# A change to a kernel

A Trainium2 kernel in raw Bass. Each change is traced through the code before it is run; then its result is given, and at the end why.

## The inputs

The reference program's inputs, by name, type and shape:

~~~text
L0_attn_x: float32 [8, 1024, 512]
L0_attn_Wq: float32 [512, 512]
L0_attn_bq: float32 [512]
L0_attn_Wk: float32 [512, 512]
L0_attn_bk: float32 [512]
L0_attn_Wv: float32 [512, 512]
L0_attn_bv: float32 [512]
L0_attn_Wo: float32 [512, 512]
L0_attn_bo: float32 [512]
L0_ffn_fast_b: float32 [16, 16]
L0_ffn_w_fc: float32 [2048, 512]
L0_ffn_w_proj: float32 [512, 2048]
L0_ffn_u: float32 [2048, 16]
L0_ffn_v: float32 [16, 512]
L0_ffn_gate: float32 []
~~~

## The kernel

This version passes the check below. Parts that the changes do not touch are left out, as marked.

~~~python
from contextlib import ExitStack
import concourse.bass as bass
from concourse import mybir
P = 128
BATCH, SEQ, D = 8, 1024, 512
HEADS, HD = 16, 32
HIDDEN, RANK = 2048, 16
WINDOW = 256
STEP = 256
TILES = STEP // P
PER_SEQ = SEQ // STEP
NSTEP = BATCH * PER_SEQ
KD = D // P
KH = HIDDEN // P
GROUP = P // HD
NGROUP = HEADS // GROUP
SLOTS = NGROUP * TILES * GROUP
NKC = WINDOW // P + 1
WIN = NKC * P
RING = 2 * STEP
ST = 3 * HD
HALF = GROUP * TILES // 2
KAPPA = 2.0 ** 15
QK_BITS = 11
LR = 6 * RANK
EXP_LN_SET = "natural_log_exp_and_others"
EPS = 1e-5
XS = 2.0 ** 11
NEG = -1e38
F32, F16, BF16, U32 = mybir.dt.float32, mybir.dt.float16, mybir.dt.bfloat16, mybir.dt.uint32
ALU, ACT, AX = mybir.AluOpType, mybir.ActivationFunctionType, mybir.AxisListType
NAT_SLOT, XT_SLOT = {22: 0}, {39: 0}
A_STATS, STAT_OUT, STAT_IN = {36: 0, 38: 1}, {41: 0}, {44: 0}
A_NORM, A_SPLIT = {46: 0, 48: 1}, {50: 0, 52: 1}
QK_SLOT = {25: (0, 0), 29: (0, 1), 31: (1, 0), 33: (1, 1), 39: (2, 0), 41: (2, 1), 47: (3, 0), 49: (3, 1)}
V_SLOT = {35: (0, 0), 37: (0, 1), 43: (1, 0), 45: (1, 1)}
STACK_SLOT = {21: 0, 29: 1, 37: 2, 44: 3}
XR_SLOT = {19: 0, 20: 1}
WO_SLOT = {18: (0, 0), 19: (0, 1), 21: (1, 0), 23: (1, 1)}
Y_NORM, B_STATS, B_NORM = {23: 0, 27: 1}, {26: 0, 30: 1}, {28: 0, 32: 1}
Z_SLOT = {40: 0}
FF1_SLOT = {44 + 2 * m: m for m in range(8)}
FF2_PIECES = 4
FF2_SLOT = {59: (0, 0), 60: (0, 1), 62: (0, 2), 64: (0, 3), 66: (1, 0), 68: (1, 1), 70: (1, 2), 74: (1, 3)}
PIECES = 8
QK_EARLY = ({25: (0, 0), 26: (0, 1), 27: (1, 0), 28: (1, 1), 29: (2, 0), 30: (2, 1), 64: (3, 0), 65: (3, 1)},
            {39: (0, 0), 40: (0, 1), 41: (1, 0), 42: (1, 1), 43: (2, 0), 44: (2, 1), 45: (3, 0), 46: (3, 1)})
# ... lines 48 to 55 stand in the diff
LAG_T, LAG_TEXP, LAG_MASK, LAG_PV, LAG_OT_HI, LAG_OT_LO = 12, 13, 14, 16, 17, 18
def need(eng, sem, value):
    if isinstance(value, int) and value <= 0:
        return
    eng.wait_ge(sem, value)
def settled_wait(eng, consts, sem, value):
    if not isinstance(value, int):
        value = eng.to_reg(value)
    eng.wait_ge(consts, 1)
    eng.wait_ge(sem, value)
class Iteration:
    def __init__(self, t, p):
        self.t, self.p = t, p
    def has(self, k):
        return not isinstance(self.t, int) or 0 <= self.t + k < NSTEP
    def step(self, k):
        return self.t + k, (self.p + k) % PER_SEQ
def run_iterations(eng, body):
    for t in range(BEGIN, NSTEP + DRAIN):
        body(Iteration(t, t % PER_SEQ))
def due(it, table, slot, lag, base, early=None, late=0):
    for back in range(3):
        if it.has(base - back):
            t, p = it.step(base - back)
            at = slot - lag + back * SLOTS
            entry = early[t].get(at - late) if early and t < 2 else table.get(at)
            if entry is not None:
                yield t, p, entry
def prologue(it, table, slot, lag):
    entry = table.get((it.t - BEGIN) * SLOTS + slot - lag)
    if entry is not None:
        yield entry
def lagged(it, slot, lag):
    j = slot - lag
    back = 0 if j >= 0 else 1
    return (it.has(-back), *it.step(-back), j + back * SLOTS)
def block_of(j):
    return j // (TILES * GROUP), j // GROUP % TILES, j % GROUP
def tile_of(p, i):
    hg, half, r = i // (2 * GROUP), i // GROUP % 2, i % GROUP
    if p:
        return hg, half, r, i
    return (hg, half, r, hg * GROUP + r) if half else None
def tiles_before(t, p):
    return t * 28 - (0, 12, 8, 4)[p]
def tiles_through(t, p, hg):
    if isinstance(t, int) and t < 0:
        return 0
    return tiles_before(t, p) + tile_of(p, 2 * GROUP * hg + 2 * GROUP - 1)[3] + 1
def group_of(tile):
    seq, n = divmod(tile, 112)
    p, n = (0, 2 * n) if n < 16 else (1 + (n - 16) // 32, (n - 16) % 32)
    return (seq * PER_SEQ + p) * NGROUP + n // (2 * GROUP)
def key_chunks(p, qc):
    c = p * TILES + qc
    return [(i, c - NKC + 1 + i) for i in range(NKC) if c - NKC + 1 + i >= 0]
def steps(nc, A, W, out):
    with ExitStack() as ctx:
        def sb(name, shape, dt):
# ... lines 115 to 142 left out
        x1 = sb("x1", [P, 2, TILES, D], F32)
        x2T = sb("x2T", [P, 2, KD, STEP], F16)
        z_h, z_m, z6 = (sb(n, [LR, STEP], BF16) for n in ("z_h", "z_m", "z6"))
        z_r = sb("z_r", [LR, STEP], F32)
        r32, sq32 = sb("r32", [P, 2, 2 * STEP], F32), sb("sq32", [P, 2, 2 * STEP], F32)
        r2 = sb("r2", [P, 2, KH, STEP], F16)
        yc = yb
        lnst = sb("lnst", [P, 4, 6], F32)
        lnmv = sb("lnmv", [P, 4, 2], F32)
        lnve = sb("lnve", [P, 4, 1], F32)
        lnrs = sb("lnrs", [P, 4, 2], F32)
        rows_hop = nc.dram_tensor("rows_hop", (2, STEP, 2), F32, kind="Internal").ap()
        x2_hop = nc.dram_tensor("x2_hop", (2, TILES, P, D), F32, kind="Internal").ap()
        qk_hop = nc.dram_tensor("qk_hop", (NGROUP, P, 4 * STEP), F16, kind="Internal").ap()
        Sb = [bank("S0"), bank("S1")]
        Tb, Ob = bank("Tb"), bank("Ob")
        Fb = [bank("F0"), bank("F1")]
        Ab, Cb = bank("Ab"), bank("Cb")
        t1w = W["t1"][:].rearrange("p m k n -> p (m k n)").bitcast(F32)
        t2w = W["t2"][:].rearrange("p a b -> p (a b)").bitcast(F32)
        w_raw = [b[:, h * 4 * D:(h + 1) * 4 * D] for b in (t1w, t2w) for h in range(2)]
        r2w = r2[:].rearrange("p a m n -> p (a m n)")
        PTw = PT[:].rearrange("p t b n -> p (t b n)")
        r2_raw = [r2w.bitcast(F32)[:, h * 4 * D:(h + 1) * 4 * D] for h in range(2)]
        f_raw = [PTw[:, 0:4 * D], PTw[:, 4 * D:8 * D], r2_raw[0], r2_raw[1], r2_raw[0], r2_raw[1], r2_raw[0], r2_raw[1]]
        f_junk = V[:, 6:8].rearrange("p c d -> p (c d)").bitcast(F16)
        f_masks = [b[:].rearrange("p a n -> p (a n)").bitcast(F16).rearrange("p (h w n) -> p h w n", h=2, w=2)[:, h]
                   for b in (sq32, r32) for h in range(2)]
        u_stack = V[:, 4:6].rearrange("p c d -> p (c d)").bitcast(BF16).rearrange("p (m c) -> p m c", m=KH)
        def carve(tile, widths):
            flat, at, out = tile, 0, []
            for w in widths:
                out.append(flat[:, at:at + w])
                at += w
            return out
        u_in, u_sc, u_r, u_part, vp, vsq, idb, idn = carve(
            x1[:].rearrange("p a i d -> p (a i d)"),
            (KH * RANK, KH * RANK, KH * RANK, 3 * KH * RANK // 2, KD * LR, KD * RANK, P // 2, P // 2))
        idb, idn = idb.bitcast(BF16), idn.bitcast(F16)
        u_in, u_sc, u_r = (b.rearrange("p (m r) -> p m r", m=KH) for b in (u_in, u_sc, u_r))
        u_part = u_part.bitcast(BF16).rearrange("p (g m r) -> p g m r", g=3, m=KH)
        vp, vsq = vp.rearrange("p (k c) -> p k c", k=KD), vsq.rearrange("p (k c) -> p k c", k=KD)
        (v_in, idf, idh, fbT, fb6, bqk, gate, red, redA, bnd, p2, inv, vss, pow_in, pow_ex, pow_out, g23, usq, s1, s2p, s2,
         h1, h2, fac, s2c, sW) = carve(
            yb[:].rearrange("p i d -> p (i d)"), (D, P, P // 2, RANK, LR, 2 * KD, 1, 9, 9, 9, 9, 9, 2, 2, 2, 2, 2, KH, KH, 4 * KD,
                                                  KD, 2 * KH, 2 * KD, KH, KD, 4))
        v_in, fbT, fb6 = v_in[0:RANK], fbT[0:RANK], fb6[0:RANK]
        idh = idh.bitcast(F16)
        bqk = bqk.rearrange("p (w c) -> p w c", w=2)
        h1, h2 = h1.rearrange("p (s m) -> p s m", s=2), h2.rearrange("p (s m) -> p s m", s=2)
        x_raw = xa[:].rearrange("p i d -> p (i d)").rearrange("p (k n) -> p k n", k=KD)
        x_first = V[:, 4:8].rearrange("p (t i) d -> p t i d", t=2)
        x_bank = (Tb, Ob)
        def natural_of(t):
            return x_first[:, t] if t < 2 else xa
        def split_source(t, i):
            return x_bank[i][:, :].rearrange("p (k n) -> p k n", k=KD) if t < 2 else x_raw[:, :, i * P:(i + 1) * P]
        def turned_of(t):
            return OT if t == 1 else xT
# ... lines 202 to 208 stand in the diff
            xr_in0 xr_in1 y_st y_mv y_ve y_rs y_n x1_done b_st b_mv b_ve b_rs b_xn b_turned x2_out0 x2_out1 x2_in0 x2_in1 b_xh b_xl
            C_full C_free z_hi z_r1 z_mid z_done F_full0 F_full1 F_free0 F_free1 r2_hi r2_sq r2_lo
            c_st c_mv c_ve c_rs c_n c_out stored0 stored1""".split()
        M = {n: sem(n) for n in names}
        column_bank = (Fb[0], Fb[0], Fb[0], Ob, Cb)
        def x2_blocks(part, i):
            return x2T[:, part, :, i * P:(i + 1) * P].rearrange("p k (a j) -> p k a j", a=GROUP)
        def landed(i):
            return r32[:, i].rearrange("p (a k j) -> p k a j", a=GROUP, k=KD)
        def w_part(w, a):
            return W["w"][:, w, :, a].rearrange("p c k n -> p c (k n)")
        NA = 6
        NC = 3
        NF = 5
        def qk_pos(t, hg):
            return hg if t < 2 else (0, 1, 3, 5)[hg]
        def v_pos(t, i):
            return 4 + i if t < 2 else (2, 4)[i]
        def a_bank(t, pos):
            return Cb if t < 2 and pos % 2 else Ab
        def a_freed(t, pos):
            t, pos = divmod(t * NA + pos, NA)
            for i in range(TILES):
                if pos == v_pos(t, i):
                    return M["V_free"], t * TILES + i + 1
            for hg in range(NGROUP):
                if pos == qk_pos(t, hg):
                    return M["Q_free"], t * NGROUP + hg + 1
        def a_wait(pe, t, pos):
            if t == 2 and pos == 0:
                pe.wait_ge(M["Q_free"], t * NGROUP)
                pe.wait_ge(M["V_free"], t * TILES)
            elif t or pos > 1:
                need(pe, *a_freed(t, pos - (2 if t < 2 else 1)))
        def xrow(ap, t, i):
            if isinstance(t, int):
                r0 = t * STEP + i * P
                return ap[r0:r0 + P, :]
            return ap[bass.ds(t * STEP + i * P, P), :]
        block = ctx.enter_context(nc.Block())
# ... lines 249 to 258 stand in the diff
            def rows_out(t):
                sp.wait_ge(M["a_rs"], t + 1)
                need(sp, M["stat_in"], (t - 3) * 16)
                sp.dma_start(rows_hop[t % 2].rearrange("(i p) c -> p i c", p=P), amv[:, t % 2]).then_inc(M["stat_out"], 16)
            def rows_in(t):
                sp.wait_ge(M["stat_out"], (t - 1) * 16)
                need(sp, M["a_xn"], (t - 2) * TILES)
                src = rows_hop[t % 2].rearrange("(o s) c -> o (s c)", o=1).to_broadcast([P, 2 * STEP])
                sp.dma_start(xrows[:].rearrange("p s c -> p (s c)"), src).then_inc(M["stat_in"], 16)
            def x2_out(t, i):
                sp.wait_ge(M["b_turned"], t * TILES + i + 1)
                need(sp, M[f"x2_in{i}"], (t - 1) * 16)
                hop = x2_hop[t % 2, i].rearrange("(b i) (a n) -> a i b n", b=GROUP, a=GROUP)
                for a in range(GROUP):
                    sp.dma_start(hop[a], sq32[a * HD:(a + 1) * HD, i].rearrange("p (b n) -> p b n", b=GROUP)
                                 ).then_inc(M[f"x2_out{i}"], 16)
            def x2_in(t, i):
                sp.wait_ge(M[f"x2_out{i}"], (t + 1) * GROUP * 16)
                need(sp, M["r2_lo"], t * (KH // 2) - 1 + i if t else 0)
                sp.dma_start(r32[:, i], x2_hop[t % 2, i]).then_inc(M[f"x2_in{i}"], 16)
            def weights():
                def load_weight(w):
                    sp.dma_start(w_raw[w], A[("Wq", "Wk", "Wv", "Wo")[w]]).then_inc(M[f"w_in{w}"], 16)
                load_natural(0)
                load_weight(0)
                for k, name in enumerate(("bq", "bk")):
                    sp.dma_start(bqk[:, k, :], A[name]).then_inc(M["small0"], 16)
                load_weight(1)
                load_natural(1)
                load_weight(2)
                sp.dma_start(W["bv"][:], A["bv"].rearrange("(a d) -> a d", a=1).to_broadcast([P, D])).then_inc(M["small1"], 16)
                sp.dma_start(W["bo"][:], A["bo"].rearrange("(a d) -> a d", a=1).to_broadcast([P, D])).then_inc(M["small1"], 16)
                sp.dma_start(u_in, A["u"].rearrange("(m p) r -> p m r", p=P)).then_inc(M["small1"], 16)
                sp.dma_start(v_in, A["v"]).then_inc(M["small1"], 16)
# ... lines 293 to 298 stand in the diff
                    sp.wait_ge(M["key_rows"], 3)
                sp.wait_ge(M["shift_turned"], n + 1)
                need(sp, M["T_full"], tiles_through(t - 1, (p - 1) % PER_SEQ, hg))
                rows = turned[ST:ST + 2 * GROUP].rearrange("p (o a) n -> p o (a n)", o=1)
                sp.dma_start(QK3[ST:ST + 2 * GROUP, hg * GROUP:(hg + 1) * GROUP, 0, :],
                             rows.to_broadcast([2 * GROUP, GROUP, STEP])).then_inc(M["shift_done"], 16)
            def stage(t, hg):
                sp.wait_ge(M["qk_hi_done"], t * NGROUP + hg + 1)
                sp.wait_ge(M["qk_lo_done"], t * NGROUP + hg + 1)
                need(sp, M[f"stacked{hg}"], t * 6 * 16)
                sp.dma_start(qk_hop[hg], qkp[:, hg % 2].rearrange("p w a n -> p (w a n)")).then_inc(M[f"qk_out{hg}"], 16)
            def stack(t, p, hg):
                ring = 1 + p % (RING // STEP)
                sp.wait_ge(M[f"qk_out{hg}"], (t + 1) * 16)
                need(sp, M["T_full"], tiles_through(t - 1, (p - 1) % PER_SEQ, hg))
                pieces = qk_hop[hg].rearrange("(r i) (j n) -> i r j n", r=GROUP, n=STEP)
                for term, parts_of in enumerate(((0, 2), (0, 3), (1, 2))):
                    for block, j in zip((0, ring), parts_of):
                        sp.dma_start(QK3[term * HD:(term + 1) * HD, hg * GROUP:(hg + 1) * GROUP, block, :],
                                     pieces[:, :, j]).then_inc(M[f"stacked{hg}"], 16)
            def body(it):
                for s in range(SLOTS):
                    ok, t, p, j = lagged(it, s, LAG_SHIFT)
                    if ok and j % 8 == 7:
                        place_shift(t, p, j // 8)
                    for t, p, _ in due(it, STAT_IN, s, 0, 3):
                        if t > 1:
                            rows_in(t)
                    for t, p, _ in due(it, STAT_OUT, s, 0, 3):
                        if t > 1:
                            rows_out(t)
                    for t, p, i in due(it, B_NORM, s, 3, -1):
                        x2_in(t, i)
                    for t, p, i in due(it, B_NORM, s, 1, -1):
                        x2_out(t, i)
                    for t, p, _ in due(it, XT_SLOT, s, 0, 3):
# ... lines 335 to 341 stand in the diff
                    for t, p, (hg, w) in due(it, QK_SLOT, s, 4, 2, QK_EARLY, 3):
                        if w == 1:
                            stage(t, hg)
                    for t, p, hg in due(it, STACK_SLOT, s, 0, 1):
                        if t > 0:
                            stack(t, p, hg)
                    for t, p, (i, piece) in due(it, FF2_SLOT, s, 6, -1):
                        if piece == FF2_PIECES - 1:
                            sp.wait_ge(M["c_out"], t * TILES + i + 1)
                            sp.dma_start(xrow(out, t, i), yc[:, i, :]).then_inc(M[f"stored{i}"], 16)
                    for t, p, i in due(it, XR_SLOT, s, 0, -1):
                        if t == 0:
                            sp.wait_ge(M["u_block"], 2)
                        need(sp, M["c_out"], (t - 2) * TILES + i + 1)
                        sp.dma_start(x1[:, p % 2, i, :], xrow(A["x"], t, i)).then_inc(M[f"xr_in{i}"], 16)
            weights()
            run_iterations(sp, body)
            for i in range(TILES):
                sp.wait_ge(M[f"stored{i}"], 16 * NSTEP)
        @block.tensor
        def _(pe):
            def turn_columns(k, cols):
                pe.wait_ge(M["col_max"], k + 1)
                need(pe, M["max_read"], k)
                if k == 3:
                    pe.wait_ge(M["a_xl"], 2 * TILES)
                for j, c in enumerate(cols):
                    mm = pe.transpose(column_bank[k][:, j * P:(j + 1) * P], c.to_broadcast([P, P]), idf)
                mm.then_inc(M["turned_max"], 1)
            def turn_x(t, i):
                pe.wait_ge(M["a_nat"], t * TILES + i + 1)
                need(pe, M["a_xl"], t * TILES)
                for k in range(KD):
                    mm = pe.transpose(x_bank[i][:, k * P:(k + 1) * P], x_first[:, t, i, k * P:(k + 1) * P], idf)
                mm.then_inc(M["x_block"], 1)
            def weights():
                pe.wait_ge(M["pool_ready"], 2)
                turn_columns(0, [red[:, 0:1]])
                for i in range(TILES):
                    turn_x(0, i)
                turn_columns(1, [red[:, c:c + 1] for c in range(1, 4)])
            def turn_piece(n, q):
                g = 4 * n + q
                pe.wait_ge(M["f_mask"], g + 1)
                if g == 0:
                    pe.wait_ge(M["pool_ready"], 3)
                    pe.wait_ge(M["neg_ready"], 1)
                    pe.wait_ge(M["max_read"], 3)
                need(pe, M["f_back"], g - 1)
                for j in range(KD):
                    for w, sign in enumerate((idh, idn)):
                        mm = pe.matmul(Fb[g % 2][:, j * P:(j + 1) * P], f_masks[g % 4][:, w, j * P:(j + 1) * P], sign,
                                       start=(w == 0), stop=(w == 1), skip_group_check=True)
                mm.then_inc(M["f_block"], 1)
            def turn_factors(h):
                pe.wait_ge(M["u_ready"], 1)
                if h == 0:
                    pe.wait_ge(M["pool_ready"], 4)
                    pe.wait_ge(M["max_read"], 5)
# ... lines 401 to 476 left out
            def values(t, i, half):
                if half == 0:
# ... lines 479 to 481 left out
                    pe.wait_ge(M["a_xl"], t * TILES + i + 1)
# ... lines 483 to 488 left out
            def queries_keys(t, hg, w):
                if t == 0 and hg == 0:
                    pe.wait_ge(M["w_lo"], w + 1)
                if w == 0:
                    a_wait(pe, t, qk_pos(t, hg))
                    pe.wait_ge(M["a_xl"], (t + 1) * TILES)
# ... lines 495 to 562 left out
            def body(it):
                for s in range(SLOTS):
# ... lines 565 to 585 left out
                    for q in range(4):
                        for n in prologue(it, PIECE_SLOT, s, 7 + q):
# ... lines 588 to 611 left out
        def _(act):
# ... lines 613 to 685 left out
            def a_hi(t, i):
                if t < 2:
                    act.wait_ge(M["x_block"], t * TILES + i + 1)
                else:
                    act.wait_ge(M["a_xn"], (t - 2) * TILES + i + 1)
                    act.wait_ge(M["A_full"], t * NA if t > 2 else NA)
                cols = slice(i * P, (i + 1) * P)
                act.activation(turned_of(t)[:, 0, :, cols], split_source(t, i), ACT.Copy).then_inc(M["a_xh"], 1)
# ... lines 694 to 727 left out
            def body(it):
                for s in range(SLOTS):
# ... lines 730 to 749 left out
                    for n in prologue(it, PIECE_LOAD, s, 0):
                        load_piece(n)
                    for q in range(4):
                        for n in prologue(it, PIECE_SLOT, s, 8 + q):
# ... lines 754 to 760 left out
                    for q in range(4):
                        for n in prologue(it, PIECE_SLOT, s, q):
# ... lines 763 to 778 left out
        def _(v):
# ... lines 780 to 886 left out
                    v.wait_ge(M["vp_full"], 1)
                    then(v.tensor_copy(vp.rearrange("p k c -> p (k c)"), Cb[:, 0:KD * LR]))
                    then(v.tensor_tensor(vsq, vp[:, :, 0:RANK], vp[:, :, 0:RANK], ALU.mult))
                    v.tensor_reduce(vss[:, 0:1], vsq, AX.XY, ALU.add).then_inc(M["col_max"], 1)
                if k == 1:
                    read_columns(4, redA[:, 8:9], 0, 1, ALU.max)
                    read_columns(4, vss[:, 1:2], 1, 2, ALU.add).then_inc(M["max_read"], 1)
                    v.wait_ge(M["max_read"], 5)
                    v.tensor_tensor(pow_in[:, 0:1], redA[:, 7:8], vss[:, 1:2], ALU.mult)
                    v.scalar_tensor_tensor(g23[:, 0:1], gate, -1.0, gate, ALU.mult, ALU.max)
                    v.tensor_copy(pow_in[:, 1:2], vss[:, 1:2]).then_inc(M["pow_in_done"], 1)
                if k == 2:
                    v.wait_ge(M["pow_in_done"], 1)
                    v.wait_ge(M["pow_done"], 1)
                    v.tensor_scalar(bnd[:, 7:8], pow_out[:, 1:2], 1.01, None, ALU.mult)
                    then(v.scalar_tensor_tensor(g23[:, 1:2], g23[:, 0:1], 23.0, pow_out[:, 0:1], ALU.mult, ALU.mult))
                    then(v.scalar_tensor_tensor(bnd[:, 8:9], redA[:, 8:9], 1.01 * D, g23[:, 1:2], ALU.mult, ALU.add))
                    inverse_powers(7, 9)
                    v.tensor_scalar(c[:, 8:9], inv[:, 8:9], 2.0 ** 6 / XS, None, ALU.mult)
                    v.tensor_tensor(c[:, 9:10], p2[:, 8:9], p2[:, 8:9], ALU.mult)
                    v.tensor_scalar(c[:, 10:11], inv[:, 7:8], 2.0 ** 14, None, ALU.mult)
                    v.tensor_scalar(c[:, 11:12], p2[:, 7:8], 2.0 ** -14, gate, ALU.mult, ALU.mult)
                    then(v.reciprocal(fac, s1))
                if k == 3:
                    v.tensor_scalar(W["c1"][:], s1, c[:, 8:9], None, ALU.mult)
                    v.tensor_scalar(fac, fac, c[:, 11:12], None, ALU.mult)
                    then(v.tensor_scalar(vp, vp, c[:, 10:11], None, ALU.mult), "fac_done")
                    then(v.tensor_copy(W["v"][:, 0], vp))
                    v.tensor_tensor(W["v"][:, 1], vp, W["v"][:, 0], ALU.subtract)
                if k == 6:
                    v.tensor_scalar(s2c, s2, c[:, 9:10], 2.0 ** -12, ALU.mult, ALU.mult).then_inc(M["s2_ready"], 1)
                if k == 7:
                    v.wait_ge(M["s2_full"], 1)
                    v.tensor_copy(W["s2"][:], Fb[0][:, :]).then_inc(M["s2_done"], 1)
            def masked_scores(t, p, j):
                hg, qc, r = block_of(j)
                c0 = key_chunks(p, qc)[0][0] * P
                need(v, M["S_exp"], t * SLOTS + j - (1 if j < SLOTS % NSM else NSM - 1))
                if j % 8 == 0:
                    need(v, M["shift_a"], t * NGROUP + hg - 1)
                settled_wait(v, W["consts"], M["S_full"], t * SLOTS + j + 1)
                v.tensor_tensor_reduce(Sm[:, j % NSM, c0:WIN], Sb[j % 2][:, c0:WIN], W["mask"][:, c0:WIN],
                                       W["c"][:, 3:4], 3e38, ALU.add, ALU.min,
                                       nmax[:, hg % 2, j % 8:j % 8 + 1]).then_inc(M["S_done"], 1)
            def turn_shift(t, hg):
                n = t * NGROUP + hg
                v.wait_ge(M["parts_done"], n + 1)
                need(v, M["shift_done"], n * 16)
                for q in range(GROUP):
                    ins = v.transpose(turned[ST:P, :, q * HD:(q + 1) * HD], parts[q * HD:(q + 1) * HD])
                ins.then_inc(M["shift_turned"], 1)
            def out_lo(t, hg):
                v.wait_ge(M["OT_hi"], t * NGROUP + hg + 1)
                v.tensor_tensor(OT[:, 1, hg, :], Ob[:, 0:STEP], OT[:, 0, hg, :], ALU.subtract).then_inc(M["OT_lo"], 1)
            def ln_stats(k, row, x, n):
                v.bn_stats(lnst[:, row, :], x).then_inc(M[k + "_st"], 1)
                settled_wait(v, W["consts"], M[k + "_st"], n + 1)
                v.bn_aggr(lnmv[:, row, :], lnst[:, row, :]).then_inc(M[k + "_mv"], 1)
                v.wait_ge(M[k + "_mv"], n + 1)
# ... lines 946 to 952 stand in the diff
                v.bn_aggr(amv[:, t % 2, i, :], lnst[:, 0, :]).then_inc(M["a_mv"], 1)
                v.wait_ge(M["a_mv"], n + 1)
                if i == TILES - 1:
                    v.tensor_scalar(ave[:, t % 2, :], amv[:, t % 2, :, 1], EPS, XS ** -2, ALU.add,
                                    ALU.mult).then_inc(M["a_ve"], 1)
            def a_rows(t, i):
                v.wait_ge(M["a_rs"], t + 1)
                x = x_first[:, t, i]
                v.tensor_scalar(x, x, amv[:, t, i, 0:1], amv[:, t, i, 1:2], ALU.subtract, ALU.mult).then_inc(M["a_nat"], 1)
            def a_lo(t, i):
                v.wait_ge(M["a_xh"], t * TILES + i + 1)
                cols = slice(i * P, (i + 1) * P)
                v.tensor_tensor(turned_of(t)[:, 1, :, cols], split_source(t, i), turned_of(t)[:, 0, :, cols],
                                ALU.subtract).then_inc(M["a_xl"], 1)
            def v_evacuate(t, p, i):
                v.wait_ge(M["A_full"], t * NA + v_pos(t, i) + 1)
                if t == 2 and i == 0:
                    v.wait_ge(M["u_block"], 2)
                need(v, M["PV_done"], (t - 2) * NGROUP)
                v.scalar_tensor_tensor(V[:, p * TILES + i, :], a_bank(t, v_pos(t, i))[:, :], W["c"][:, 2:3], W["bv"][:],
                                       ALU.mult, ALU.add).then_inc(M["V_free"], 1)
            def qk_hi(t, hg):
                v.wait_ge(M["Q_free"], t * NGROUP + hg + 1)
                if hg > 1:
                    v.wait_ge(M[f"qk_out{hg - 2}"], (t + 1) * 16)
                else:
                    need(v, M[f"qk_out{hg + 2}"], t * 16)
                v.tensor_copy(qkp[:, hg % 2, :, 0], qk32[:, hg % 2]).then_inc(M["qk_hi_done"], 1)
            def y_evacuate(t, i):
                v.wait_ge(M["C_full"], t * NC + i + 1)
                need(v, M[f"stored{i}"], (t - 1) * 16)
                v.scalar_tensor_tensor(yb[:, i], Cb[:, :], W["c"][:, 4:5], W["bo"][:], ALU.mult,
                                       ALU.add).then_inc(M["C_free"], 1)
            def y_stats(t, i):
                n = t * TILES + i
                v.wait_ge(M["C_free"], t * TILES + i + 1)
                ln_stats("y", 1, yb[:, i], n)
                v.tensor_scalar(lnve[:, 1, :], lnmv[:, 1, 1:2], EPS, None, ALU.add).then_inc(M["y_ve"], 1)
            def y_norm(t, i):
                n = t * TILES + i
                v.wait_ge(M["y_rs"], n + 1)
                v.tensor_scalar(yb[:, i], yb[:, i], lnmv[:, 1, 0:1], lnrs[:, 1, 0:1], ALU.subtract,
                                ALU.mult).then_inc(M["y_n"], 1)
            def b_stats(t, p, i):
                n = t * TILES + i
                v.wait_ge(M["x1_done"], n + 1)
                ln_stats("b", 2, x1[:, p % 2, i, :], n)
                v.tensor_scalar(lnve[:, 2, :], lnmv[:, 2, 1:2], EPS, XS ** -2, ALU.add,
                                ALU.mult).then_inc(M["b_ve"], 1)
            def b_norm(t, p, i):
                n = t * TILES + i
                v.wait_ge(M["b_rs"], n + 1)
                v.tensor_scalar(yb[:, i], x1[:, p % 2, i, :], lnmv[:, 2, 0:1], lnrs[:, 2, 0:1], ALU.subtract,
                                ALU.mult).then_inc(M["b_xn"], 1)
            def b_turn(t, i):
                n = t * TILES + i
                v.wait_ge(M["b_xn"], n + 1)
                need(v, M["r2_lo"], t * (KH // 2) - 1 + i if t else 0)
                v.transpose(sq32[:, i].rearrange("p (b k j) -> p k b j", b=GROUP, k=KD),
# ... lines 1012 to 1044 left out
            def body(it):
                for s in range(SLOTS):
# ... lines 1047 to 1111 left out
                    for w in prologue(it, {VALUE_SCALE: 2}, s, 8):
                        value_consts()
                    for w in prologue(it, {WO_SCALE: 3}, s, 0):
                        output_max()
                    for w in prologue(it, {WO_SCALE: 3}, s, 6):
                        output_scale()
                    for w in prologue(it, {WO_SCALE: 3}, s, 10):
                        weight_lo(w)
                    for n in prologue(it, PIECE_SLOT, s, 4):
                        thresholds(n)
                    for q in range(4):
                        for n in prologue(it, PIECE_SLOT, s, 5 + q):
                            ternary(n, q)
                    for k in prologue(it, CONST_SLOT, s, 0):
                        ffn_consts(k)
            weights()
            run_iterations(v, body)
        @block.gpsimd
        def _(g):
            def rstd(k, row, n):
                g.wait_ge(M[k + "_ve"], n + 1)
                g.tensor_tensor(lnrs[:, row, 0:1], lnve[:, row, :], W["nhalf"][:], ALU.pow).then_inc(M[k + "_rs"], 1)
            zero = g.to_reg(0.0)
            def a_rstd(t):
                g.wait_ge(M["a_ve"], t + 1)
                g.tensor_tensor(amv[:, t % 2, :, 1], ave[:, t % 2, :], W["nhalf"][:].to_broadcast([P, TILES]),
                                ALU.pow).then_inc(M["a_rs"], 1)
            def a_norm(t, i):
                n = (t - 2) * TILES + i
                g.wait_ge(M["stat_in"], (t - 1) * 16)
                g.wait_ge(M["xt_in"], (t - 1) * 16)
                x = x_raw[:, :, i * P:(i + 1) * P]
                mean, rs = (xrows[:, i * P:(i + 1) * P, c].rearrange("p (k n) -> p k n", k=1).to_broadcast([P, KD, P])
                            for c in range(2))
                g.tensor_tensor(x, x, mean, ALU.subtract).then_inc(M["a_sub"], 1)
                g.wait_ge(M["a_sub"], n + 1)
                g.tensor_tensor(x, x, rs, ALU.mult).then_inc(M["a_xn"], 1)
            def weights():
                g.memset(W["nhalf"][:], -0.5).then_inc(W["consts"], 1)
                g.memset(idf, 0.0)
                g.memset(W["mask"][:], 0.0)
                g.memset(W["zsel"][:], -1.0)
                g.memset(W["ksel"][:], 0.0)
                g.memset(parts[:], 0.0)
                g.memset(pow_ex, 0.5).then_inc(M["pool_ready"], 1)
                g.wait_ge(M["pool_ready"], 1)
                g.affine_select(out=idf, in_=idf, compare_op=ALU.not_equal, fill=1.0, base=0,
                                pattern=[[-1, P]], channel_multiplier=1).then_inc(M["pool_ready"], 1)
                g.wait_ge(M["pool_ready"], 2)
                g.tensor_copy(idh, idf).then_inc(M["pool_ready"], 1)
                g.tensor_copy(idb, idf).then_inc(M["pool_ready"], 1)
                a_rstd(0)
                m0, m2 = W["mask"][:, 0:P], W["mask"][:, WIN - P:WIN]
                g.affine_select(out=m0, in_=m0, compare_op=ALU.is_gt, fill=NEG, base=0,
                                pattern=[[1, P]], channel_multiplier=-1)
                g.affine_select(out=m2, in_=m2, compare_op=ALU.is_ge, fill=NEG, base=0,
                                pattern=[[-1, P]], channel_multiplier=1)
                for col, group in ((0, 3), (1, 5)):
                    zs = W["zsel"][:, col:col + 1]
# ... lines 1171 to 1177 stand in the diff
                    last.then_inc(M["key_rows"], 1)
                    g.wait_ge(M["key_rows"], part + 1)
                g.memset(QK3[ST:P, :, 0, :], 0.0)
                for h in range(HEADS):
                    r = h % GROUP
                    last = g.tensor_copy(QK3[ST:P, h, 1:, :].rearrange("p b n -> p (b n)"),
# ... lines 1184 to 1189 stand in the diff
                    ins.then_inc(M["pool_step"], 1)
                    g.wait_ge(M["pool_step"], n)
                if k == 4:
                    g.wait_ge(M["fac_done"], 1)
                    step(g.tensor_tensor(u_sc, u_in, fac.rearrange("p (m o) -> p m o", o=1).to_broadcast([P, KH, RANK]),
                                         ALU.mult), 1)
                    step(g.tensor_copy(u_part[:, 0], u_sc), 2)
                    step(g.tensor_tensor(u_r, u_sc, u_part[:, 0], ALU.subtract), 3)
                if k == 5:
                    g.memset(u_stack[:, :, LR:P], 0.0)
                    step(g.tensor_copy(u_part[:, 1], u_r), 4)
                    step(g.tensor_tensor(u_part[:, 2], u_r, u_part[:, 1], ALU.subtract), 5)
                    for n, part in enumerate((0, 1, 2, 0, 1, 0)):
                        last = g.tensor_copy(u_stack[:, :, n * RANK:(n + 1) * RANK], u_part[:, part])
                    last.then_inc(M["u_ready"], 1)
            def shift_parts(t, hg):
                n = t * NGROUP + hg
                grp = nmax[:, hg % 2, :].rearrange("p (a r) -> p a r", a=TILES)
                lses, sms, ism = (b[:, hg % 2, :].rearrange("p (a r) -> p a r", a=TILES) for b in (lse, sums, isum))
                g.wait_ge(M["isum_done"], n + 1)
                g.tensor_tensor(shift_c[:], sms, ism, ALU.mult)
                g.tensor_tensor(shift_d[:], grp, lses, ALU.subtract).then_inc(M["shift_cd"], 1)
                g.wait_ge(M["shift_cd"], n + 1)
                g.tensor_tensor(shift[:], shift_d[:], shift_c[:], ALU.subtract).then_inc(M["shift_a"], 1)
                g.wait_ge(M["shift_a"], n + 1)
                scale = W["c"][:, 13:14].rearrange("p (a r) -> p a r", r=1).to_broadcast([P, TILES, GROUP])
                g.tensor_tensor(shift_u[:], shift[:], scale, ALU.mult).then_inc(M["shift_b"], 1)
                g.wait_ge(M["shift_b"], n + 1)
                need(g, M["shift_turned"], n)
                g.tensor_tensor(parts[:, :, 0:GROUP], shift[:], scale, ALU.mult).then_inc(M["parts_hi"], 1)
                g.wait_ge(M["parts_hi"], n + 1)
                g.tensor_tensor(parts[:, :, GROUP:2 * GROUP], shift_u[:], parts[:, :, 0:GROUP],
                                ALU.subtract).then_inc(M["parts_done"], 1)
            def mask_tile(t, p, i):
                hg, half, r, n = tile_of(p, i)
                settled_wait(g, W["consts"], M["T_exp"], tiles_before(t, p) + n + 1)
                blk = PT[:, (tiles_before(t, p) + n) % NPT, 0:3:2, :]
                if half == 0:
                    g.affine_select(out=blk, in_=blk, compare_op=ALU.is_gt, fill=zero, base=0,
                                    pattern=[[0, 2], [-1, P]], channel_multiplier=1).then_inc(M["T_masked"], 1)
                else:
                    g.affine_select(out=blk, in_=blk, compare_op=ALU.is_ge, fill=zero, base=0,
                                    pattern=[[0, 2], [1, P]], channel_multiplier=-1).then_inc(M["T_masked"], 1)
            def qk_lo(t, hg):
                g.wait_ge(M["qk_hi_done"], t * NGROUP + hg + 1)
                g.tensor_tensor(qkp[:, hg % 2, :, 1], qk32[:, hg % 2], qkp[:, hg % 2, :, 0],
                                ALU.subtract).then_inc(M["qk_lo_done"], 1)
            def first_residual(t, p, i):
                n = t * TILES + i
                g.wait_ge(M["y_n"], n + 1)
                g.wait_ge(M[f"xr_in{i}"], (t + 1) * 16)
                g.tensor_tensor(x1[:, p % 2, i, :], yb[:, i], x1[:, p % 2, i, :], ALU.add).then_inc(M["x1_done"], 1)
            def square(t, m):
                g.wait_ge(M[f"F_free{m % 2}"], t * NF + m // 2 + 1)
                need(g, M["r2_lo"], t * (KH // 2) + m - 1)
                g.tensor_tensor(sq32[:, m % 2], r32[:, m % 2], r32[:, m % 2], ALU.mult).then_inc(M["r2_sq"], 1)
            def second_residual(t, p, i):
                n = t * TILES + i
                g.wait_ge(M["c_n"], n + 1)
                g.tensor_tensor(yc[:, i, :], yc[:, i, :], x1[:, p % 2, i, :], ALU.add).then_inc(M["c_out"], 1)
            def body(it):
                for s in range(SLOTS):
# ... lines 1252 to 1257 left out
                    for t, p, i in due(it, A_STATS, s, 2, 3):
                        if t > 1 and i == TILES - 1:
                            a_rstd(t)
# ... lines 1261 to 1338 left out
~~~

## The check

Each version is built for the chip and then run in the instruction-level simulator with its race detector on. The run must end, and the outputs must be finite and agree with the reference within bounds. A version can fail by a data race, a semaphore race, a deadlock, NaN or inf, wrong values, a read of memory that it has not written, or a refusal by the build. The simulator fills memory that was never written with NaN and refuses most reads of bytes that still belong to an earlier tile. The race detector takes semaphore waits and drains, with what follows from them, as order. Queue order serves between TensorE's matmuls and transposes, except in the row-tile case below; on another engine it does not order a compute instruction's write after an earlier compute instruction's read, whatever the distance. It also counts as data races, when nothing orders them, two engines on one PSUM bank and 32-partition quadrant, reads included; two matmuls from different row tiles of one tiling mode into one bank and quadrant; and two Pool instructions in which different Q7 cores both read or both write the same 16 partitions, the cores being counted from each operand's start partition. A wait on an engine's compute instruction covers its earlier compute instructions. Most reads of SBUF or PSUM bytes last written under another tensor's name are refused, padding included.

## Change 1, to the kernel above

~~~diff
--- before.py
+++ after.py
@@ -48,8 +48,8 @@
 V_EARLY = ({66: (0, 0), 67: (0, 1), 68: (1, 0), 69: (1, 1)}, {47: (0, 0), 48: (0, 1), 49: (1, 0), 50: (1, 1)})
 FIRST_STACK = {35: 0, 37: 1, 39: 2, 75: 3}
 SECOND_X, VALUE_SCALE, WO_SCALE = 24, 25, 62
-PIECE_SLOT = {34: 0, 60: 1, 66: 2, 73: 3, 80: 4, 87: 5, 95: 6, 103: 7}
-PIECE_LOAD = {75: 4, 82: 5, 89: 6, 96: 7}
+PIECE_SLOT = {58: 0, 64: 1, 69: 2, 76: 3, 81: 4, 88: 5, 94: 6, 100: 7}
+PIECE_LOAD = {78: 4, 85: 5, 90: 6, 97: 7}
 CONST_SLOT = {86: 0, 89: 1, 91: 2, 92: 3, 93: 4, 94: 5, 113: 6, 115: 7}
 BEGIN, DRAIN = -2, 3
 LAG_EXP, LAG_PARTS, LAG_SHIFT, LAG_PLACE = 1, 2, 4, 5
@@ -202,7 +202,7 @@
         names = """w_in0 w_in1 w_in2 w_in3 small0 small1 pool_ready key_rows w_hi w_lo w_scale col_max turned_max
             max_read qk_consts attn_consts f_in0 f_in1 f_in2 f_in3 f_in4 f_in5 f_in6 f_in7 f_sums f_mask f_block f_back neg_ready
             dve_step fac_done pool_step fb6_done vp_full pow_in_done pow_done s2_ready s2_full s2_done u_ready u_block u_back
-            xn_in0 xn_in1 xt_in a_nat x_block a_st a_mv a_ve a_rs stat_out stat_in a_sub a_xn a_xh a_xl
+            xn_in0 xn_in1 xn_in2 xt_in a_nat x_block a_st a_mv a_ve a_rs stat_out stat_in a_sub a_xn a_xh a_xl
             A_full Q_free V_free qk_hi_done qk_lo_done qk_out0 qk_out1 qk_out2 qk_out3 stacked0 stacked1 stacked2 stacked3
             S_full S_done S_exp lse_done isum_done shift_cd shift_a shift_b parts_hi parts_done shift_turned shift_done
             T_full T_exp T_masked PV_done OT_hi OT_lo
@@ -249,10 +249,10 @@
         @block.sync
         def _(sp):
             def load_natural(t):
-                if t > 1:
+                if t > 2:
                     sp.wait_ge(M["a_xl"], t * TILES)
                 rows = A["x"][t * STEP:(t + 1) * STEP, :].rearrange("(i p) d -> p i d", p=P)
-                sp.dma_start(natural_of(t)[:], rows).then_inc(M[f"xn_in{t % 2}"], 16)
+                sp.dma_start(natural_of(t)[:], rows).then_inc(M[f"xn_in{min(t, 2)}"], 16)
             def load_turned(t):
                 sp.wait_ge(M["a_mv"], (t + 1) * TILES)
                 sp.dma_start(x_raw.rearrange("p k n -> p (k n)"), A["xt"][t]).then_inc(M["xt_in"], 16)
@@ -293,6 +293,7 @@
                 sp.dma_start(fbT, A["fast_b"]).then_inc(M["small1"], 16)
                 sp.dma_start(gate, A["gate"].rearrange("(a b) -> a b", a=1).to_broadcast([P, 1])).then_inc(M["small1"], 16)
                 load_weight(3)
+                load_natural(2)
             def place_shift(t, p, hg):
                 n = t * NGROUP + hg
                 if n == 0:
@@ -335,7 +336,7 @@
                         if t > 1:
                             load_turned(t)
                     for t, p, _ in due(it, NAT_SLOT, s, 0, 3):
-                        if t > 1:
+                        if t > 2:
                             load_natural(t)
                     for hg in prologue(it, FIRST_STACK, s, 0):
                         stack(0, 0, hg)
@@ -946,7 +947,7 @@
             def a_stats(t, i):
                 n = t * TILES + i
                 if i == 0:
-                    v.wait_ge(M[f"xn_in{t % 2}"], (t // 2 + 1) * 16)
+                    v.wait_ge(M[f"xn_in{min(t, 2)}"], max(t - 1, 1) * 16)
                     need(v, M["stat_out"], (t - 3) * 16)
                 v.bn_stats(lnst[:, 0, :], natural_of(t)[:, i, :]).then_inc(M["a_st"], 1)
                 v.wait_ge(M["a_st"], n + 1)
@@ -1171,7 +1172,6 @@
                     last = g.affine_select(out=zs, in_=zs, compare_op=ALU.is_ge, fill=0.0, base=-group * RANK,
                                            pattern=[[0, 1]], channel_multiplier=1)
                 last.then_inc(M["pool_ready"], 1)
-                a_rstd(1)
                 for part in range(2):
                     last = g.affine_select(out=W["ksel"][:], in_=W["ksel"][:], compare_op=ALU.not_equal, fill=KAPPA,
                                            base=-ST - part * GROUP, pattern=[[-1, GROUP]], channel_multiplier=1)
@@ -1184,6 +1184,7 @@
                                          W["ksel"][ST:P, r:r + 1].to_broadcast([P - ST, RING]))
                 last.then_inc(M["key_rows"], 1)
                 g.wait_ge(M["key_rows"], 3)
+                a_rstd(1)
                 g.wait_ge(M["qk_consts"], 1)
             def low_rank_factors(k):
                 def step(ins, n):
~~~

### Trace

1. Hunks in order.
 - `PIECE_SLOT` becomes 58, 64, 69, 76, 81, 88, 94, 100, and `PIECE_LOAD` becomes 78, 85, 90, 97. Touched: `f_raw`, `f_junk`, `f_masks`, the Fb banks, `f_mask`, `f_block`, `f_back`.
 - A semaphore `xn_in2` is added.
 - `load_natural` waits only for t > 2 and increments `xn_in{min(t,2)}`.
 - `weights()` on sync ends with `load_natural(2)`, which writes `xa`.
 - The body issues natural loads only for t > 2.
 - `a_stats` waits `xn_in{min(t, 2)}` for `max(t - 1, 1) * 16`.
 - On gpsimd, `a_rstd(1)` moves from before the `ksel` selects to after `wait_ge(M["key_rows"], 3)`.

2. Semaphore count. The names list adds up to 129 before the change, and one is added. With `W["consts"]` that is about 131 of the 256 that the Trainium skill's overview gives. It fits.

3. Values on `xn_in`. Step 0 does 16 on `xn_in0` and waits max(-1,1)*16 = 16. Step 1 does 16 on `xn_in1` and waits 16. Step 2 waits 16 on `xn_in2`, step 3 waits 32, a middle step 17 waits 256, and step 31 waits 480. The loads on `xn_in2` are t = 2, 3, ..., 31, so after load t the count is (t-1)*16. All waits are reachable.

4. Can load 3's increments meet the wait for 16 on `xn_in2`? The Trainium skill's DMA page warns that two DMAs in flight on one semaphore can fill each other's count. Load 3 waits `a_xl` >= 6. The sixth `a_xl` comes from `a_lo(2, 1)`, behind `a_xh`, `a_xn`, and `stat_in`, `xt_in` of step 2. `load_turned(2)` waits `a_mv` >= 6, which the vector engine gives only after passing its `xn_in2` wait. The same chain holds for 4 with `a_xl` >= 8. Only one load is ever in flight, so this closes.

5. Duplicated or lost load. `due` with base 3 yields t = 2 at iteration -1, slot 22; `if t > 2` drops it. `weights()` issues it once. t = 3 comes at iteration 0, slot 22. Each step is loaded exactly once.

6. Does the early write of `xa` meet a reader or writer? `natural_of(t)` for t < 2 is `x_first`, in V. `split_source` for t < 2 is the PSUM pair `x_bank`. So steps 0 and 1 never touch `xa` in the printed lines. The next writers are `load_turned(2)`, behind `a_mv` >= 6, and then `a_norm(2)`, behind `xt_in` >= 16. The read in `a_stats(2)` waits for `xn_in2` >= 16. `w_raw` lies in t1 and t2, and the carved scratch lies in `x1` and `yb`. No printed alias but `x_raw`, through which those accesses go, falls on `xa`. Its declaration and some weight preparation are in left-out lines, so a scratch use there cannot be read.

7. Sync queue: `load_natural(2)` has no wait and follows `load_weight(3)`, which has none either. Nothing new can block there. The source rows are 512 to 767, inside the 8192.

8. The moved `a_rstd(1)`. It waits `a_ve` >= 2, given by the vector engine at the end of `a_stats(1, 1)`. That in turn needs `xn_in1` and `a_st`, `a_mv`; `need(stat_out, -32)` drops. It now comes after the `QK3` copies, whose only waits are on `key_rows`, incremented by the same queue: 1, 2, then 3. It still comes before `wait_ge(M["qk_consts"], 1)`, so no waiter on `a_rs` >= 2 sits in front of a blocked gpsimd in any new way. `pool_ready` still reaches 5 with no dependence on `a_rs`. Consumers of `a_rs` >= 2 are `a_rows(1, i)`, and they get it later but surely. Its outputs `amv[:, 1]` share no bytes with `ksel` or `QK3`, and the `key_rows` wait stands between. This closes.

9. Piece slots, SLOTS = 4*2*4 = 32. Does a reload overwrite a buffer still read? Pieces 2, 4, 6 share `r2_raw[0]` and 3, 5, 7 share `r2_raw[1]`. The last `ternary` of piece n is at slot +8: piece 2 at 77, load 4 at 78; piece 3 at 84, load 5 at 85; piece 4 at 89, load 6 at 90; piece 5 at 96, load 7 at 97. The offset is +9, exactly that of the old tables (66 to 75, 87 to 96). Any wait in `load_piece` therefore meets work placed earlier.

10. The smallest gap is now 5 (64 to 69, 76 to 81). Vector engine: piece 3 ternary at 81..84, thresholds(4) at 85, ternary(4) from 86. The tensor engine turns piece 3 at 83..86 and piece 4 at 88..91. Scalar copies back at 84..87 and 89..92. PE wait: `need(f_back, g - 1)`; at g = 16 (slot 88) it needs 15, so copies up to (3,2), slot 86. The `f_masks` ring of 4: ternary g = 16 at slot 86 needs block 12 of slot 83. No wait looks forward in slots. Order holds with gap 5.

11. Piece 0 now starts at 58. `turn_piece(0,0)` is at 65 and waits `max_read` >= 3, met already before the old slot 41. Column turn 3 uses Ob and turn 4 uses Cb, neither of them Fb. On the vector engine `output_max` is at 62, ahead of `thresholds(0)` in the same slot; `output_scale` at 68 precedes `thresholds(1)` at 68. The old table already put `thresholds(1)` between those two.

12. Late reads of `f_raw[0]`, `f_raw[1]` in `PT`. Piece 1's ternary ends at slot 72, and its scalar copy back at 75. The first tile of step 0 has i = 4 (half 1), with its exponential at 64 + 13 + 4 = 81. The scalar engine has already waited for piece 1's blocks by then, which follow `f_mask`. So `PT` is not written early.

13. `f_junk` in V[6:8]. Starting later only moves it farther from the reads of `x_first[:, 1]`. Its end is about slot 103, while the step 3 value chunks come after 121. The `r32`, `sq32` masks end at 110, and `b_turn(0)` starts at 124.

14. Constants. `ffn_consts(2)` at 91 uses `s1` of pieces 0 to 3; thresholds(3) is at 80. `ffn_consts(6)` at 113 uses `s2`; thresholds(7) is at 104. `s2_full` and Fb[0] at 115 come after the last turn at 110. The slots of `turn_factors` and its bank are left out; pieces 5 to 7 move against it by one to three slots.

15. Weighing. No fault is found in the printed lines. The riskiest new access is the unguarded DMA into `xa`, closed by steps 0 and 1 living in V and PSUM and by `xn_in2` plus `a_mv` >= 6. What remains is hidden scratch use of `xa` or a hidden count tied to the piece order. The forecast is a pass.

Verdict before the run: it passes the check (chance of passing: 80 in 100).

### Result

The version passed the check. It also gave the right result on a Trainium2 chip.

## Why change 1 passed

A near version failed with a semaphore race:

~~~text
SemaphoreRace: SP (I-66) increments semaphore 143:xn_in0 from 16 to 32 and is not ordered after DVE (I-34634)'s wait for it >= 16, which can be met by SP (I-52) (incremented it to 16) and also by this update: on hardware the wait may pass after either.
~~~

From that version to this one:

~~~diff
--- before.py
+++ after.py
@@ -49,6 +49,6 @@
 FIRST_STACK = {35: 0, 37: 1, 39: 2, 75: 3}
 SECOND_X, VALUE_SCALE, WO_SCALE = 24, 25, 62
-PIECE_SLOT = {34: 0, 60: 1, 66: 2, 73: 3, 80: 4, 87: 5, 95: 6, 103: 7}
-PIECE_LOAD = {75: 4, 82: 5, 89: 6, 96: 7}
+PIECE_SLOT = {58: 0, 64: 1, 69: 2, 76: 3, 81: 4, 88: 5, 94: 6, 100: 7}
+PIECE_LOAD = {78: 4, 85: 5, 90: 6, 97: 7}
 CONST_SLOT = {86: 0, 89: 1, 91: 2, 92: 3, 93: 4, 94: 5, 113: 6, 115: 7}
 BEGIN, DRAIN = -2, 3
@@ -203,5 +203,5 @@
             max_read qk_consts attn_consts f_in0 f_in1 f_in2 f_in3 f_in4 f_in5 f_in6 f_in7 f_sums f_mask f_block f_back neg_ready
             dve_step fac_done pool_step fb6_done vp_full pow_in_done pow_done s2_ready s2_full s2_done u_ready u_block u_back
-            xn_in0 xn_in1 xt_in a_nat x_block a_st a_mv a_ve a_rs stat_out stat_in a_sub a_xn a_xh a_xl
+            xn_in0 xn_in1 xn_in2 xt_in a_nat x_block a_st a_mv a_ve a_rs stat_out stat_in a_sub a_xn a_xh a_xl
             A_full Q_free V_free qk_hi_done qk_lo_done qk_out0 qk_out1 qk_out2 qk_out3 stacked0 stacked1 stacked2 stacked3
             S_full S_done S_exp lse_done isum_done shift_cd shift_a shift_b parts_hi parts_done shift_turned shift_done
@@ -253,5 +253,5 @@
                     sp.wait_ge(M["a_xl"], t * TILES)
                 rows = A["x"][t * STEP:(t + 1) * STEP, :].rearrange("(i p) d -> p i d", p=P)
-                sp.dma_start(natural_of(t)[:], rows).then_inc(M[f"xn_in{t % 2}"], 16)
+                sp.dma_start(natural_of(t)[:], rows).then_inc(M[f"xn_in{min(t, 2)}"], 16)
             def load_turned(t):
                 sp.wait_ge(M["a_mv"], (t + 1) * TILES)
@@ -948,5 +948,5 @@
                 n = t * TILES + i
                 if i == 0:
-                    v.wait_ge(M[f"xn_in{t % 2}"], (t // 2 + 1) * 16)
+                    v.wait_ge(M[f"xn_in{min(t, 2)}"], max(t - 1, 1) * 16)
                     need(v, M["stat_out"], (t - 3) * 16)
                 v.bn_stats(lnst[:, 0, :], natural_of(t)[:, i, :]).then_inc(M["a_st"], 1)
@@ -1173,5 +1173,4 @@
                                            pattern=[[0, 1]], channel_multiplier=1)
                 last.then_inc(M["pool_ready"], 1)
-                a_rstd(1)
                 for part in range(2):
                     last = g.affine_select(out=W["ksel"][:], in_=W["ksel"][:], compare_op=ALU.not_equal, fill=KAPPA,
@@ -1186,4 +1185,5 @@
                 last.then_inc(M["key_rows"], 1)
                 g.wait_ge(M["key_rows"], 3)
+                a_rstd(1)
                 g.wait_ge(M["qk_consts"], 1)
             def low_rank_factors(k):
~~~

The change issues `load_natural(2)` at the end of the sync engine's `weights()` with no wait in front. The place that could most easily break is the count on the load semaphores.

In the near version that load still incremented `xn_in{t % 2}`, so `xn_in0` received 16 from load 0 and 16 more from load 2. The vector engine's first `a_stats` wait asks only for 16. The message names this pair: I-66 raises `xn_in0` from 16 to 32 and is not ordered after the wait for 16.

The rule is the message's: a wait must not be one that a later increment, ordered neither after the wait nor after the increments it counted, can also meet. The Trainium skill's DMA page gives the chip side: two DMAs in flight on one semaphore can fill each other's count before either has fully landed.

Here `xn_in{min(t, 2)}` gives loads 0 and 1 a semaphore each, with one increment of 16 each. Loads from 2 on share `xn_in2`, where the wait is `max(t - 1, 1) * 16`. Load 3 comes behind `a_xl` >= 6, which follows step 2's wait, so no two are in flight there.

In the original kernel the shared name was safe because load 2 waited `a_xl` >= 4, which comes after the step 0 wait.

The trace in hindsight. The forecast was right. Steps 3 and 4 decided it: they recount the values 16, 32, 256 and 480, and show that load 3 follows step 2's wait. The trace never asked what load 2 would have done on `xn_in0`, which is the near version's fault; its count of one increment on that semaphore closes it only implicitly. The doubts of steps 6 and 14, on scratch use of `xa` and on the slots of `turn_factors`, rested on left-out lines; the pass settles them for the simulator, and the chip run gave the right result. Steps 9, 10 and 12 relied on unprinted waits in `load_piece`, `ternary` and the scalar engine's copy back.

To carry over. When a DMA is moved ahead of the wait that held it back, check every wait on the semaphore it increments: an earlier load's lower threshold must not be reachable with the moved load's increments, unless these are ordered after that wait or after the increments it counted.
